# A change to a kernel

A Trainium2 kernel in raw Bass. Each change is traced through the code before it is run; then its result is given, and at the end why.

## The inputs

The reference program's inputs, by name, type and shape:

~~~text
x: float32 [12500, 64]
src: int32 [212500]
dst: int32 [212500]
edge_attr_64: float32 [212500, 64]
edge_weight: float32 [212500]
L0_gnn_Wf1: float32 [64, 64]
L0_gnn_bf1: float32 [64]
L0_gnn_Wf2: float32 [64, 64]
L0_gnn_bf2: float32 [64]
L0_gnn_Wl: float32 [64, 64]
L0_gnn_bl: float32 [64]
L0_gnn_gamma: float32 [64]
L0_gnn_beta: float32 [64]
L1_gnn_W1: float32 [64, 64]
L1_gnn_b1: float32 [64]
L1_gnn_W2: float32 [64, 64]
L1_gnn_b2: float32 [64]
~~~

## The kernel

This version passes the check below. Parts that the changes do not touch are left out, as marked.

~~~python
from contextlib import ExitStack
import concourse.bass as bass
from concourse import mybir
F32 = mybir.dt.float32
BF16 = mybir.dt.bfloat16
I32 = mybir.dt.int32
ALU = mybir.AluOpType
ACT = mybir.ActivationFunctionType
AX = mybir.AxisListType
P = 128
D = 64
T = 8
S = 4
# ... lines 14 to 20 left out
FAR = float(1 << 20)
CAPT = 18
CAP = CAPT * P
KEEP = 15 * P
STRIDE = CAP + T
RW = 3 * D + 4
RUN = 26
EXTRA = 30
# ... lines 29 to 39 left out
def program(nc, n_nodes, n_edges, x, x_t, src, dst, dst_next, dst_rows, firsts, group_dst, ew, rbf, w, out, wxh_rows, x1_rows, sorted_rows, q_block_row,
            seed_rows, rel_rows, region_rows, run_rows, key_rows, part_rows):
    NB, NBP, NG, NQ = sizes(n_nodes, n_edges)
    NT = NG * T
# ... lines 44 to 52 left out
    with ctx:
# ... lines 54 to 109 left out
        edges_space = sb("edges_space", [P, 11 * NT // 2])
        src_i, dst_i = (edges_space[:, k * NT:(k + 1) * NT].bitcast(I32) for k in range(2))
        ew_s = edges_space[:, 2 * NT:3 * NT]
        hi_s, lo_s, hi_d, lo_d, far = (
            edges_space[:, 3 * NT + k * (NT // 2):3 * NT + (k + 1) * (NT // 2)].bitcast(BF16) for k in range(5))
        meta_f = edges_space[:, 0:2 * NT].rearrange("p (n k) -> p n k", k=2)
        meta_b = edges_space[:, 0:2 * NT].bitcast(BF16).rearrange("p (n k) -> p n k", k=4)
        start_f = edges_space[:, 3 * NT + NT // 2:3 * NT + 3 * (NT // 2)]
        moved = edges_space[:, 2 * NT:2 * NT + NT // 2].bitcast(BF16)
        octet_blocks = edges_space[:, 2 * NT + NT // 2:2 * NT + NT // 2 + NG].bitcast(BF16).rearrange("p (g k) -> p g k", k=2)
# ... lines 120 to 125 left out
        node_iota = sb("node_iota", [P, 2])
        node_iota_i = sb("node_iota_i", [P, 2], I32)
        iota = sb("iota", [P, 2 * P], BF16)
        iota_rep = sb("iota_rep", [P, P, RUN], BF16)
        block_iota = sb("block_iota", [P, NB, T], BF16)
# ... lines 131 to 133 left out
        node_1, block_row, extra_row, flag_f, low, high, bad = (scalars[:, k:k + 1] for k in range(7))
        ident_b = sb("ident_b", [P, P], BF16)
        ones = sb("ones", [P, P], BF16)
        ones_f = sb("ones_f", [P, P])
        tri = sb("tri", [P, P], BF16)
        not_tri = sb("not_tri", [P, P], BF16)
# ... lines 140 to 180 left out
        below = spaces[0][:, NT:2 * NT]
        dst_rows_i = spaces[0][:, NT:NT + GH * T * P].bitcast(I32)
        FZ = (CAP - KEEP) // P * RW // 2
# ... lines 184 to 198 left out
            def step(ins):
                ins.then_inc(s, 1)
                n[0] += 1
                e.wait_ge(s, n[0])
# ... lines 203 to 212 left out
        def counting(layer, hi):
# ... lines 214 to 224 left out
            def vector(e):
# ... lines 226 to 232 left out
                with e.Fori(0, NG // (2 * HG)) as i:
                    for u in range(2):
                        e.wait_ge(c_mm[u], i + 1)
                        for n, of, to in ((NA, eighth, eighth_of), (8, place, place_of)):
                            tiles_ = of[:, bass.ds(i * (2 * HG * T) + u * HG * T, HG * T)]
                            last = e.tensor_tensor(
                                to[u][:, :, :, :],
                                tiles_.rearrange("p (g t) -> p g t", t=T).unsqueeze(2).broadcast_to([P, HG, n, T]),
                                iota[:, 0:n].unsqueeze(1).unsqueeze(3).broadcast_to([P, HG, n, T]), ALU.is_equal)
# ... lines 242 to 247 left out
                step(e.tensor_scalar(at_block, iota[0:M, 0:T], row_f[0:M, 0:1], None, ALU.is_equal))
                step(e.tensor_tensor(pair.rearrange("p (b t) -> p b t", t=T),
                                     ps_cnt[0:M, 0:8 * T].rearrange("p (b t) -> p b t", t=T),
                                     at_block[:, None, :].broadcast_to([M, 8, T]), ALU.mult))
                step(e.tensor_reduce(at_block, pair.rearrange("p (b t) -> p b t", t=T), AX.X, ALU.add))
                step(e.tensor_scalar(block_of, iota[0:M, 0:NA], row_f[0:M, 1:2], None, ALU.is_equal))
                step(e.tensor_tensor(spread.rearrange("p (a b) -> p a b", b=8),
                                     block_of.unsqueeze(2).broadcast_to([M, NA, 8]),
                                     at_block[:, None, :].broadcast_to([M, NA, 8]), ALU.mult))
                e.wait_ge(c_tot, 2)
                step(e.tensor_copy(cnt[0][:, :], ps_rank[:, 0:NB]))
                step(e.tensor_scalar(cnt[0][:, :], cnt[0][:, :], float(ROWS_Q - 1), None, ALU.add))
# ... lines 260 to 271 left out
                step(e.tensor_tensor(
                    q_cmp[:, :, :], a[:, None, :].broadcast_to([P, QC, NB]),
                    q_num[:, :].unsqueeze(2).broadcast_to([P, QC, NB]), ALU.is_le))
                step(e.tensor_reduce(q_blk[:, :], q_cmp[:, :, :], AX.X, ALU.add))
                step(e.tensor_copy(q_blk_i[:, :], q_blk[:, :]))
                step(e.tensor_tensor(b[:, :], a[:, :], cnt[0][:, :], ALU.subtract))
                step(e.tensor_scalar(run[:, :], b[:, :], float(ROWS_Q), None, ALU.mult))
# ... lines 279 to 298 left out
                    e.dma_start(q_block_row[0, :].rearrange("(c p) -> p c", p=P), q_blk_i[:, :]).then_inc(c_dma, 16)
                e.wait_ge(c_dma, 16)
                e.dma_start(q_row[:, :], q_block_row).then_inc(c_dma2, 16)
                e.wait_ge(c_dma2, 16)
            return vector, tensor, scalar
        first = stage_sems(1)
        s_const, s_in, s_x, s_zero, s_fill, s_d, s_pool, s_meta, s_ends, s_rel, s_bad, s_sum, s_keys, s_rep = (
            first(f"s_{k}") for k in ("const", "in", "x", "zero", "fill", "d", "pool", "meta", "ends", "rel", "bad", "sum", "keys",
                                      "rep"))
        w_f, w_b, w_add, w_hi, w_r1, w_mid, w_lo = (
            first(f"wxh_{k}") for k in ("f", "b", "add", "hi", "r1", "mid", "lo"))
        w_parts, r_out = first("wxh_parts"), first("rel_out")
        WX = 4
        w_ld = [first(f"wxh_ld{u}") for u in range(WX)]
        ps_wxh = [ps_f, ps_x]
        wxh_rest = [f_s[:, :, :], rest[:, :].rearrange("p (t d) -> p t d", d=D)]
        x_by_feature = [in_t[:, :], hid_t[:, :], *(window[:, u * T * P:(u + 1) * T * P].bitcast(F32) for u in range(2))]
        wxh_f = agg[:, :, :]
        fill = sorted_rows.rearrange("(c p r) w -> c p (r w)", p=P, r=FR)
        GN = NBP // T
        def set_up():
            memsets = ((ident, 0.0), (ident_b, 0.0), (ones, 1.0), (ones_f, 1.0), (zeros, 0.0), (shift, 0.0),
                       (eps, 1e-5), (sorted_i, 0), (local_i, 0), (near_i, 0))
            made = 3 + len(memsets) + 1
            with nc.Block() as block:
                @block.gpsimd
                def _(e):
                    e.iota(iota_i, pattern=[[1, 2 * P]], base=0, channel_multiplier=0).then_inc(s_pool, 1)
                    e.iota(node_iota_i[:, :], pattern=[[P, 2]], base=0, channel_multiplier=1).then_inc(s_pool, 1)
                    e.iota(q_num_i[:, :], pattern=[[P, QC]], base=0, channel_multiplier=1).then_inc(s_pool, 1)
                    for t, v in memsets:
                        e.memset(t[:, :], v).then_inc(s_pool, 1)
                    e.memset(before8[:, :, :], 1.0).then_inc(s_pool, 1)
                    e.wait_ge(s_pool, made)
                    for t in (ident, ident_b):
                        e.affine_select(out=t[:, :], in_=t[:, :], compare_op=ALU.not_equal, fill=1.0,
                                        base=0, pattern=[[-1, P]], channel_multiplier=1).then_inc(s_const, 1)
                    e.affine_select(out=shift[:, :], in_=shift[:, :], compare_op=ALU.not_equal, fill=1.0,
                                    base=EXTRA, pattern=[[-1, P]], channel_multiplier=1).then_inc(s_const, 1)
                    e.affine_select(out=tri[:, :], in_=ones[:, :], compare_op=ALU.is_gt, fill=0.0,
                                    base=0, pattern=[[1, P]], channel_multiplier=-1).then_inc(s_const, 1)
                    e.affine_select(out=before8[:, :, :], in_=before8[:, :, :], compare_op=ALU.is_gt, fill=0.0,
                                    base=0, pattern=[[1, T], [-1, T]], channel_multiplier=0).then_inc(s_const, 1)
                @block.sync
                def _(e):
                    e.dma_start(dst_rows_i[0:GP, :], dst_rows).then_inc(s_rel, 16)
                    e.dma_start(firsts_i[0:GP, :], firsts).then_inc(s_rel, 16)
                    e.dma_start(group_dst_i[:, :], group_dst.broadcast_to([P, 2 * NG])).then_inc(s_ends, 16)
                    for t, a in ((src_i, src), (dst_i, dst), (next_i, dst_next), (ew_s, ew)):
                        e.dma_start(t[:, :], a).then_inc(s_in, 16)
                    e.dma_start(xs[:, :, :], x.rearrange("(b p) d -> p b d", p=P)).then_inc(s_x, 16)
                    e.wait_ge(s_zero, 1)
                    regions = region_rows[0:(NB - 1) * STRIDE, :].rearrange("(b r) w -> b r w", r=STRIDE)[:, KEEP:CAP, :]
                    e.dma_start(regions.rearrange("b (p k) w -> p b (k w)", p=P),
                                fill_zeros[:, None, :].broadcast_to([P, NB - 1, FZ])).then_inc(s_fill, 16)
                    e.dma_start(region_rows[(NB - 1) * STRIDE:(NB - 1) * STRIDE + CAP, :].rearrange("(p c k) w -> p c (k w)", p=P, k=FZ // (RW // 2)),
                                fill_zeros[:, None, :].broadcast_to([P, CAPT // (FZ // (RW // 2)), FZ])).then_inc(s_fill, 16)
                    e.dma_start(run_rows[NB * CAP:NB * CAP + TAIL, :], fill_zeros[0:TAIL, 0:SW // 2].bitcast(BF16)).then_inc(s_fill, 16)
                    for g in range(GN):
                        e.wait_ge(w_lo, g + 1)
                        e.dma_start(part_rows[g * T * P:(g + 1) * T * P, :].rearrange("(b p) w -> p b w", p=P),
                                    wxh[:, g * T:(g + 1) * T, :, :].rearrange("p b c d -> p b (c d)")).then_inc(w_parts, 16)
                    e.wait_ge(s_fill, 48)
                    e.wait_ge(s_x, 16)
                    e.wait_ge(w_parts, 16 * GN)
                @block.scalar
                def _(e):
                    for k, a in w.items():
                        e.dma_start(wts[k][:, :], a).then_inc(w_b, 16)
                    def load(g):
                        if g >= WX:
                            e.wait_ge(w_f, g - WX + 1)
                        e.dma_start(x_by_feature[g % WX], x_t[g * P:(g + 1) * P, :]).then_inc(w_ld[g % WX], 16)
                    def high_part(g):
                        e.wait_ge(w_add, g + 1)
                        e.copy(wxh[:, g * T:(g + 1) * T, 0, :], wxh_f[:, g * T:(g + 1) * T, :]).then_inc(w_hi, 1)
                    def middle_part(g):
                        e.wait_ge(w_r1, g + 1)
                        e.copy(wxh[:, g * T:(g + 1) * T, 1, :], wxh_rest[g % 2]).then_inc(w_mid, 1)
                    for g in range(WX):
# ... lines 379 to 388 stand in the diff
                            load(g + WX)
# ... lines 390 to 398 stand in the diff
                    def products(g):
                        e.wait_ge(w_ld[g % WX], 16 * (g // WX + 1))
                        if g >= 2:
                            e.wait_ge(w_add, g - 1)
                        for k in range(T // 2):
                            last = e.matmul(ps_wxh[g % 2][:, k * P:(k + 1) * P], x_by_feature[g % WX][:, k * P:(k + 1) * P],
                                            wts["wl"][:, :], start=True, stop=True)
                        last.then_inc(w_f, 1)
                    products(0)
                    products(1)
                    e.wait_ge(s_const, 5)
                    e.wait_ge(s_bad, 1)
                    e.matmul(ps_h[:, P:2 * P], ones_f[:, :], diag[:, :], start=True, stop=True).then_inc(s_sum, 1)
                    for g in range(2, GN):
                        products(g)
                @block.vector
                def _(e):
                    e.memset(fill_zeros, 0.0).then_inc(s_zero, 1)
                    step = stepper(e, s_d)
                    e.wait_ge(s_pool, made)
                    step(e.tensor_copy(iota[:, :], iota_i))
                    step(e.tensor_copy(q_num[:, :], q_num_i[:, :]))
                    step(e.tensor_copy(node_iota[:, :], node_iota_i[:, :]))
                    e.wait_ge(s_ends, 16)
                    first, spread = (t[:, :] for t in group_ends)
                    step(e.tensor_copy(first, group_dst_i[:, 0:NG]))
                    step(e.tensor_copy(spread, group_dst_i[:, NG:2 * NG]))
                    step(e.tensor_tensor(spread, spread, first, ALU.subtract))
                    step(e.tensor_reduce(high, spread, AX.X, ALU.max))
                    step(e.tensor_scalar(flag_f, high, P - 0.5, None, ALU.is_lt))
                    step(e.tensor_scalar(first, first, float((NB - 1) * P), None, ALU.min))
                    step(e.tensor_copy(base_i[:, :], first))
                    e.wait_ge(s_rel, 32)
                    step(e.tensor_scalar(firsts_f[0:GP, :], firsts_i[0:GP, :], float((NB - 1) * P), None, ALU.min))
                    for h in range(GH):
                        group = slice(h * T * P, (h + 1) * T * P)
                        last = e.tensor_scalar(rel[0:GP, group], dst_rows_i[0:GP, group], firsts_f[0:GP, h:h + 1], None, ALU.subtract)
                    last.then_inc(s_rel, 1)
                    e.wait_ge(s_in, 64)
                    for a, hi, lo in ((src_i, hi_s, lo_s), (dst_i, hi_d, lo_d)):
                        step(e.tensor_scalar(shifted, a[:, :], 7, None, ALU.logical_shift_right))
                        step(e.tensor_copy(hi[:, :], shifted))
                        step(e.tensor_scalar(shifted, a[:, :], P - 1, None, ALU.bitwise_and))
                        step(e.tensor_copy(lo[:, :], shifted))
                    step(e.tensor_tensor(below, next_i, dst_i, ALU.is_lt))
                    e.sem_inc(s_keys, 1)
                    step(e.tensor_reduce(bad, below, AX.X, ALU.add))
                    e.wait_ge(s_const, 5)
                    e.tensor_scalar(diag[:, :], ident[:, :], bad, None, ALU.mult).then_inc(s_bad, 1)
                    def add(g):
                        e.wait_ge(w_f, g + 1)
                        e.tensor_tensor(wxh_f[:, g * T:(g + 1) * T, :], ps_wxh[g % 2].rearrange("p (t d) -> p t d", d=D),
                                        wts["bl"][:, None, :].broadcast_to([P, T, D]), ALU.add).then_inc(w_add, 1)
                    def rest_part(g):
                        blocks = slice(g * T, (g + 1) * T)
                        e.wait_ge(w_hi, g + 1)
                        if g >= 2:
                            e.wait_ge(w_lo, g - 1)
                        e.tensor_tensor(wxh_rest[g % 2], wxh_f[:, blocks, :], wxh[:, blocks, 0, :], ALU.subtract).then_inc(w_r1, 1)
                    def low_part(g):
                        blocks = slice(g * T, (g + 1) * T)
                        e.wait_ge(w_mid, g + 1)
                        e.tensor_tensor(wxh[:, blocks, 2, :], wxh_rest[g % 2], wxh[:, blocks, 1, :], ALU.subtract).then_inc(w_lo, 1)
                    e.wait_ge(w_b, 16 * len(w))
                    for g in range(GN + 2):
                        if g < GN:
                            add(g)
                        if 0 <= g - 1 < GN:
                            rest_part(g - 1)
                        if 0 <= g - 2 < GN:
                            low_part(g - 2)
                    grouped = lambda a: a.rearrange("p (g t) -> p g t", t=T)
                    e.wait_ge(s_sum, 1)
                    step(e.tensor_reduce(low, ps_h[:, P:2 * P], AX.X, ALU.max))
                    step(e.scalar_tensor_tensor(out=sorted_i[:, :], in0=low, scalar=0.5, in1=flag_f,
                                                op0=ALU.is_lt, op1=ALU.mult))
                    step(e.tensor_scalar(far[:, :], hi_s[:, :], float(NB), FAR, ALU.is_ge, ALU.mult))
# ... lines 476 to 488 stand in the diff
                    step(e.tensor_scalar(block_row, node_iota[:, 0:1], float(CAP), None, ALU.mult))
                    step(e.tensor_scalar(extra_row, node_iota[:, 0:1], float(EXTRA), float(RUN), ALU.is_lt, ALU.mult))
                    step(e.tensor_tensor(extra_row, extra_row, node_iota[:, 0:1], ALU.mult))
# ... lines 492 to 497 stand in the diff
            in_, d_, x_, u_ = (shared_sem(f"reload_{k}") for k in ("in", "d", "x", "u"))
            word = tmp_space[:, 0:NT].bitcast(I32)
            gate = only_if(flag_of(layer), False)
            with nc.Block() as block:
                @block.sync
                @gate
                def _(e):
                    for t, a in ((src_i, src), (dst_i, dst), (ew_s, ew)):
                        e.dma_start(t[:, :], a).then_inc(in_, 16)
                    e.wait_ge(in_, 48)
                    if layer == 0:
                        e.dma_start(wxh_rows.rearrange("(b p) d -> p b d", p=P), wxh_f).then_inc(x_, 16)
                        e.wait_ge(x_, 16)
                    if layer:
                        e.dma_start(x1_rows.rearrange("(b p) d -> p b d", p=P), x1[:, 0:NB, :]).then_inc(x_, 16)
                        e.wait_ge(x_, 16)
                @block.vector
                @gate
                def _(e):
                    step = stepper(e, d_)
                    e.wait_ge(in_, 48)
                    for a, hi, lo in ((src_i, hi_s, lo_s), (dst_i, hi_d, lo_d)):
                        step(e.tensor_scalar(word, a[:, :], 7, None, ALU.logical_shift_right))
                        step(e.tensor_copy(hi[:, :], word))
                        step(e.tensor_scalar(word, a[:, :], P - 1, None, ALU.bitwise_and))
                        step(e.tensor_copy(lo[:, :], word))
                    step(e.tensor_scalar(far[:, :], hi_s[:, :], float(NB), FAR, ALU.is_ge, ALU.mult))
                @block.scalar
                @gate
                def _(e):
                    if layer:
                        e.copy(agg[:, 0:NB, :], x1[:, 0:NB, :]).then_inc(u_, 1)
        def count_again(layer, hi):
            vector, tensor, scalar = counting(layer, hi)
            gate = only_if(flag_of(layer), False)
            with nc.Block() as block:
                block.vector(gate(vector))
                block.tensor(gate(tensor))
                block.scalar(gate(scalar))
        def messages(layer, hi, lo, idx, table):
            rows_, gathered_, rbf_ = (S, T, W), (S, T, D), (S, T * D)
            found = carve(layer, rows_, gathered_, rbf_)
            rows, gathered, rbf_s = found[0:S], found[S:2 * S], found[2 * S:3 * S]
            xg, sc = ([sem(f"m{layer}_{k}_{j}") for j in range(S)] for k in ("xg", "sc"))
            ld = [shared_sem(f"m_ld_{j}") for j in range(S)]
            pad = shared_sem("m_pad")
            gi, m, lo_w, oh, rk, bs, rn, ww, pr, pr2, c1, c2, c3, po, h1, si, f2, f1 = (
                shared_sem(f"m_{k}") for k in (
                    "gi", "m", "lo", "oh", "rk", "bs", "rn", "ww", "pr", "pr2", "c1", "c2", "c3", "po",
                    "h1", "si", "f2", "f1"))
            gate = only_if(flag_of(layer), False)
            passes = NG // S
            tiles = lambda i, j: bass.ds(i * (S * T) + j * T, T)
            def sync(e):
                r = rbf.rearrange("(b p) n -> b p n", p=P)
                with e.Fori(0, passes) as i:
                    for j in range(S):
                        e.wait_ge(h1, count_of(i, j, S))
                        own_part = slice(j % BATCH * T * D, (j % BATCH + 1) * T * D)
                        e.dma_start(rbf_s[j], r[bass.ds(i * (S // BATCH) + j // BATCH, 1), :, own_part]
                                    .rearrange("b p n -> (b p) n")).then_inc(ld[j], 16)
            def scalar(e):
                with e.Fori(0, passes) as i:
                    for j in range(S):
                        e.wait_ge(sc[j], i * (16 * T) + 16 * T)
                        e.copy(rows[j][:, :, D], lo[:, tiles(i, j)]).then_inc(lo_w, 1)
                        if layer == 0:
                            e.wait_ge(f2, count_of(i, j, 1))
                            e.wait_ge(h1, count_of(i, j))
                            e.activation(hid_t[:, :], ps_h[:, :], ACT.Silu, bias=wts["bf1"][:, 0:1]).then_inc(si, 1)
                if layer == 0:
                    e.copy(agg[:, :, :], xs[:, :, :])
            def tensor(e):
                with e.Fori(0, passes) as i:
                    for j in range(S):
                        e.wait_ge(rn, count_of(i, j, 1))
                        e.wait_ge(oh, count_of(i, j))
                        for t in range(T):
                            e.matmul(ps_rank[:, 0:NB], tri[:, :], onehot[j % 2][:, t, :],
                                     start=(t == 0), stop=(t == T - 1))
                        for t in range(T):
                            last = e.matmul(ps_cnt[:, 0:NB], ones[:, :], onehot[j % 2][:, t, :],
# ... lines 580 to 592 left out
            def vector(e):
                with e.Fori(0, passes) as i:
                    for j in range(S):
# ... lines 596 to 600 left out
                        e.tensor_tensor(onehot[j % 2][:, :, :], hi[:, at].unsqueeze(2).broadcast_to([P, T, NB]),
                                        iota[:, None, 0:NB].broadcast_to([P, T, NB]), ALU.is_equal).then_inc(oh, 1)
                        e.wait_ge(c3, count_of(i, j, 1))
                        e.tensor_tensor(same[:, :, :], hi[:, at].unsqueeze(2).broadcast_to([P, T, T]),
                                        hi[:, at].unsqueeze(1).broadcast_to([P, T, T]), ALU.is_equal).then_inc(c1, 1)
                        e.wait_ge(c1, count_of(i, j))
                        e.tensor_tensor(same[:, :, :], same[:, :, :], before8[:, :, :], ALU.mult).then_inc(c2, 1)
# ... lines 608 to 617 left out
                        e.tensor_tensor(masked[:, :, :], onehot[j % 2][:, :, :],
                                        base[:, None, :].broadcast_to([P, T, NB]), ALU.mult).then_inc(ww, 1)
# ... lines 620 to 635 left out
                        other = f_s[:, :, :] if layer == 0 else ew_s[:, at].unsqueeze(2).broadcast_to([P, T, D])
                        e.tensor_tensor(rows[j][:, :, 0:D], rows_in, other, ALU.mult).then_inc(m, 1)
# ... lines 638 to 692 left out
        def sorted_messages():
# ... lines 694 to 723 left out
            with nc.Block() as block:
# ... lines 725 to 749 left out
                def _(e):
                    seed(e, si, fe, hw, mw)
                    def hidden(i, j):
                        e.wait_ge(f2, count_of(i, j, 2))
                        e.wait_ge(h1, count_of(i, j))
                        e.activation(hid[j % 2][:, :], ps_hid[j % 2], ACT.Silu, bias=wts["bf1"][:, 0:1]).then_inc(si, 1)
                    def filters(i, j):
                        e.wait_ge(m, count_of(i, j, 2))
                        e.wait_ge(f2, count_of(i, j))
                        e.activation(filters_t[j % 2], ps_f[:, :], ACT.Identity, bias=wts["bf2_col"][:, 0:1]).then_inc(fe, 1)
                    def high_part(i, j):
                        e.wait_ge(sc[j], i * (16 * T) + 16 * T)
                        e.wait_ge(bk, count_of(i, j))
                        e.copy(rows_b[j][:, :, 0:D], msg).then_inc(hw, 1)
                    def middle_part(i, j):
                        e.wait_ge(r1, count_of(i, j))
                        e.copy(rows_b[j][:, :, D:2 * D], left).then_inc(mw, 1)
# ... lines 767 to 785 left out
                def _(e):
                    seed(e, rk, h1, f2, xw, bk)
                    empty = block_iota[:, :, :].rearrange("p n t -> p (n t)")[:, 0:PAIRS]
# ... lines 789 to 793 left out
                    def blocks(i, j):
                        e.wait_ge(ww, count_of(i, j, 1))
                        for t in range(0, T, TQ):
                            e.matmul(counts, not_tri[:, :], onehot_n((j + 1) % 2)[:, :, t:t + TQ], start=(t == 0), stop=False)
                        e.wait_ge(oh, count_of(i, j))
                        for t in range(0, T, TQ):
                            e.matmul(counts, tri[:, :], onehot_n(j % 2)[:, :, t:t + TQ], start=False, stop=(t + TQ == T))
# ... lines 801 to 804 left out
                        last = e.matmul(ps_pairs[0:NB, NB * TQ:PAIRS], block_of_octet[j % 2][:, 1, :], moved[:, tiles(i, j)],
# ... lines 806 to 844 left out
                    for t in range(0, T, TQ):
                        last = e.matmul(counts, not_tri[:, :], onehot_n((S - 1) % 2)[:, :, t:t + TQ],
# ... lines 847 to 851 left out
                def _(e):
                    seed(e, oh, ob, wi, c1, c2, c3, bs, ba, ww, pr, pr2, po, m, r1, lw, me)
                    def block_onehot(i, j):
                        e.wait_ge(rk, count_of(i, j, 1))
                        e.wait_ge(ww, count_of(i, j, 2))
                        e.tensor_tensor(onehot_n(j % 2), hi_s[:, tiles(i, j)].unsqueeze(1).broadcast_to([P, NB, T]),
                                        block_iota[:, :, :], ALU.is_equal).then_inc(oh, 1)
                        e.tensor_tensor(block_of_octet[j % 2][:, :, :], iota[:, None, 0:NB].broadcast_to([P, 2, NB]),
                                        octet_blocks[:, bass.ds(i * S + j, 1), :].rearrange("p g k -> p (g k)").unsqueeze(2)
                                        .broadcast_to([P, 2, NB]), ALU.is_equal).then_inc(ob, 1)
                    def node_window(i, j):
                        e.wait_ge(rl[j // BATCH], i * 16 + 16)
                        e.wait_ge(xw, count_of(i, j, 2))
                        e.tensor_scalar(window_t[:, j % 2, :], rel_of[j],
                                        node_iota[:, 0:1], None, ALU.is_equal).then_inc(wi, 1)
                    def earlier(i, j):
                        at = tiles(i, j)
                        e.wait_ge(c3, count_of(i, j, 1))
                        e.tensor_tensor(same[:, :, :], hi_s[:, at].unsqueeze(2).broadcast_to([P, T, T]),
                                        hi_s[:, at].unsqueeze(1).broadcast_to([P, T, T]), ALU.is_equal).then_inc(c1, 1)
                        e.wait_ge(sc[j], i * (16 * T) + 16 * T)
                        e.tensor_copy(rows_f[j][:, :, RW // 2 - 2:RW // 2], meta_f[:, at, :]).then_inc(me, 1)
                        e.wait_ge(c1, count_of(i, j))
                        e.tensor_tensor(same[:, :, :], same[:, :, :], before8[:, :, :], ALU.mult).then_inc(c2, 1)
                    def positions(i, j):
# ... lines 877 to 887 left out
                        e.tensor_tensor(masked_n, onehot_n(j % 2), base_ps.unsqueeze(2).broadcast_to([P, NB, T]),
                                        ALU.mult).then_inc(ww, 1)
# ... lines 890 to 895 left out
                        e.scalar_tensor_tensor(out=pos[j][:, :], in0=rank8[:, :], scalar=float(CAP), in1=start_f[:, tiles(i, j)],
                                               op0=ALU.min, op1=ALU.add).then_inc(po, 1)
                    def products(i, j):
# ... lines 899 to 901 left out
                        e.tensor_tensor(product, ps_x[:, :], filters_t[j % 2], ALU.mult).then_inc(m, 1)
                    def rest_part(i, j):
                        e.wait_ge(lw, count_of(i, j, 1))
                        e.wait_ge(hw, count_of(i, j))
                        e.tensor_tensor(left, msg, rows_b[j][:, :, 0:D], ALU.subtract).then_inc(r1, 1)
                    def low_part(i, j):
                        e.wait_ge(mw, count_of(i, j))
                        e.tensor_tensor(rows_b[j][:, :, 2 * D:3 * D], left, rows_b[j][:, :, D:2 * D],
                                        ALU.subtract).then_inc(lw, 1)
# ... lines 911 to 936 left out
                    step(e.tensor_scalar(flag_f, high, float(CAP) + 0.5, None, ALU.is_lt))
                    step(e.scalar_tensor_tensor(out=local_i[:, :], in0=low, scalar=float(KEEP) - 0.5, in1=flag_f,
                                                op0=ALU.is_gt, op1=ALU.mult))
# ... lines 940 to 964 left out
        valid = edges_space[:, KW + NB * CAPT + NB:KW + NB * CAPT + NB + NB * RUN // 2].bitcast(BF16).rearrange(
            "p (c r) -> p c r", r=RUN)
        spare = edges_space[:, KW + NB * CAPT + NB + NB * RUN // 2:11 * NT // 2]
        x1_parts = tmp_space[:, 0:NB * PARTS * D // 2].bitcast(BF16).rearrange("p (b c d) -> p b c d", c=PARTS, d=D)
        by_part = lambda ps: ps[:, 0:PARTS * D].rearrange("p (c d) -> p d c", c=PARTS)
        def region_sums():
# ... lines 971 to 985 left out
            chosen, not_past = (a[0:NB, b:b + NB * EXTRA].rearrange("p (c n) -> p c n", n=EXTRA)
# ... lines 987 to 1000 left out
            with nc.Block() as block:
# ... lines 1002 to 1004 left out
                def _(e):
                    for b in range(NB):
# ... lines 1007 to 1009 left out
                        e.dma_start(ring_f[b % R], region_rows[b * STRIDE:b * STRIDE + CAP, :].rearrange("(p t) w -> p (t w)", p=P)
# ... lines 1011 to 1013 left out
                def _(e):
                    for b in range(NB):
                        to = slice(b * CAPT, (b + 1) * CAPT)
                        e.wait_ge(ld[b % R], 16 * (b // R + 1))
                        e.copy(keys[:, :, to], ring_b[b % R][:, :, 3 * D:3 * D + 2].rearrange("p t k -> p k t")).then_inc(kc, 1)
                        e.copy(ew_k[:, to], ring_t[b % R][:, :, RW // 2 - 1]).then_inc(kd, 1)
                @block.tensor
                @gate
                def _(e):
                    for b in range(NB):
# ... lines 1024 to 1027 left out
                        if b == STARTS - 2:
                            e.wait_ge(d_, n_counts)
                            e.matmul(ps_rank[0:NB, 0:NB], tri[0:NB, 0:NB], extras_b, start=True, stop=True)
                            e.matmul(ps_cnt[:, 0:NB], ones[0:NB, :], extras_b, start=True, stop=True).then_inc(tot, 1)
                        if b == LOOKUP:
                            e.wait_ge(d_, n_starts)
                            e.matmul(ps_table[:, 0:2 * NB], zeros[0:NB, :], iota[0:NB, 0:2 * NB], start=True, stop=False)
                            for c in range(NB):
                                e.matmul(ps_table[0:EXTRA, 2 * c:2 * c + 2], chosen[:, c, :], firsts[:, c, :],
# ... lines 1037 to 1048 left out
                def _(e):
                    step = stepper(e, d_)
                    e.memset(keys[:, :, NB * CAPT:KW], 0.0)
                    def pair_counts():
                        step(e.tensor_reduce(by_octet, ps_pairs[0:NB, 0:NB * TQ].rearrange("p (n t) -> p n t", t=TQ), AX.X, ALU.add))
                        step(e.tensor_scalar(late, ps_pairs[0:NB, NB * TQ:PAIRS], -1.0, None, ALU.add))
                        step(e.tensor_tensor(late_blocks, block_iota[0:NB, :, :], late[:, None, :].broadcast_to([NB, NB, T]),
# ... lines 1056 to 1058 left out
                        step(e.tensor_scalar(late_counts, late_counts, -1.0, None, ALU.mult))
                    def counts():
# ... lines 1061 to 1069 left out
                        step(e.tensor_tensor(starts, a, pairs, ALU.subtract))
                        step(e.tensor_scalar(starts, starts, block_row[0:NB, :], None, ALU.add))
                        step(e.tensor_scalar(extras, pairs, (LEVELS + 1) * RUN + 0.5, 4.0 * EXTRA, ALU.is_gt, ALU.mult))
                        for k in range(LEVELS):
                            step(e.scalar_tensor_tensor(out=extras, in0=pairs, scalar=(k + 1) * RUN + 0.5, in1=extras,
                                                        op0=ALU.is_gt, op1=ALU.add))
                        step(e.tensor_copy(extras_b, extras))
                    def places_of_extras():
# ... lines 1078 to 1080 left out
                        step(e.tensor_scalar(near_i[:, :], high, EXTRA + 0.5, None, ALU.is_lt))
                        step(e.tensor_tensor(ends_, ranks, extras, ALU.add))
                        places_ = iota[0:NB, None, 0:EXTRA].broadcast_to([NB, NB, EXTRA])
                        step(e.tensor_tensor(chosen, places_, ranks.unsqueeze(2).broadcast_to([NB, NB, EXTRA]), ALU.is_ge))
                        step(e.tensor_tensor(not_past, places_, ends_.unsqueeze(2).broadcast_to([NB, NB, EXTRA]), ALU.is_lt))
                        step(e.tensor_tensor(chosen, chosen, not_past, ALU.mult))
                        step(e.tensor_copy(mains[:, :, 0], starts))
                        step(e.tensor_copy(mains[:, :, 1], pairs))
                        step(e.tensor_scalar(ranks, ranks, -1.0, float(RUN), ALU.add, ALU.mult))
                        step(e.tensor_tensor(firsts[:, :, 0], starts, ranks, ALU.subtract))
                        step(e.tensor_tensor(firsts[:, :, 1], pairs, ranks, ALU.add))
                    def lists():
                        e.wait_ge(tab, 1)
                        listed = ps_table[:, 0:2 * NB].rearrange("p (c k) -> p c k", k=2)
                        step(e.tensor_scalar(run_row, listed[:, :, 0], extra_row, None, ALU.add))
                        step(e.tensor_scalar(base[:, :], listed[:, :, 1], extra_row, None, ALU.subtract))
                        step(e.tensor_tensor(valid, iota[:, None, 0:RUN].broadcast_to([P, NB, RUN]),
                                             base[:, :].unsqueeze(2).broadcast_to([P, NB, RUN]), ALU.is_lt))
# ... lines 1099 to 1125 left out
        def split_x1():
# ... lines 1127 to 1134 left out
            with nc.Block() as block:
# ... lines 1136 to 1145 left out
                def _(e):
                    for k, (ps, a, b) in enumerate(halves):
                        e.wait_ge(kt, k + 1)
                        e.copy(across[:, a:b, :], ps[:, 0:(b - a) * (P // 2)].bitcast(BF16).rearrange("p (c q) -> p c q", q=P)
                               ).then_inc(ke, 1)
                    for c, at in enumerate(chunks):
                        e.copy(x1_parts[:, at, 0, :], x1[:, at, :]).then_inc(h_, 1)
                        if c:
                            e.wait_ge(r_, c)
                            e.copy(x1_parts[:, chunks[c - 1], 1, :], agg[:, chunks[c - 1], :]).then_inc(m_, 1)
                    e.wait_ge(r_, len(chunks))
                    e.copy(x1_parts[:, chunks[-1], 1, :], agg[:, chunks[-1], :]).then_inc(m_, 1)
                @block.gpsimd
                @gate
                def _(e):
                    for c, at in enumerate(chunks):
                        e.wait_ge(h_, c + 1)
                        e.tensor_tensor(agg[:, at, :], x1[:, at, :], x1_parts[:, at, 0, :], ALU.subtract).then_inc(r_, 1)
                @block.vector
                @gate
                def _(e):
                    for c, at in enumerate(chunks):
                        e.wait_ge(m_, c + 1)
                        e.tensor_tensor(x1_parts[:, at, 2, :], agg[:, at, :], x1_parts[:, at, 1, :], ALU.subtract).then_inc(l_, 1)
# ... lines 1170 to 1176 left out
        def source_rows():
# ... lines 1178 to 1180 left out
            key_bc = [spaces[1][:, u * (CAP // 2):(u + 1) * (CAP // 2)].bitcast(BF16) for u in range(KB)]
            at = KB * CAP // 2
# ... lines 1183 to 1198 left out
            with nc.Block() as block:
# ... lines 1200 to 1202 left out
                def _(e):
                    def load(b):
                        if b >= KB:
                            e.wait_ge(oh, 2 * (b - KB) + 2)
                        e.dma_start(key_bc[b % KB], key_rows[b * CAPT:(b + 1) * CAPT, :].rearrange("(o t) p -> o (t p)", o=1)
                                    .broadcast_to([P, CAP])).then_inc(ld[b % KB], 16)
                    for b in range(KB):
                        load(b)
                    for b in range(NB):
# ... lines 1212 to 1215 left out
                        e.dma_start(run_rows[b * CAP:(b + 1) * CAP, :].rearrange("(p t) w -> p (t w)", p=P),
# ... lines 1217 to 1221 left out
                def _(e):
                    def select(n):
# ... lines 1224 to 1227 left out
                        e.tensor_scalar(which[n % 2], key_bc[b % KB][:, (n % 2) * U * P:(n % 2 + 1) * U * P], node_1, None,
                                        ALU.is_equal).then_inc(oh, 1)
                    def multiply(n):
# ... lines 1231 to 1234 left out
                        e.tensor_tensor(msg[n % 2], ps_rows[n % 2],
                                        ew_k[:, n * U:(n + 1) * U].unsqueeze(2).broadcast_to([P, U, D]),
                                        ALU.mult).then_inc(m, 1)
                    def low_part(n):
                        e.wait_ge(mw, n + 1)
                        to = rows_b[n // 2 % OB][:, half(n), :]
                        e.tensor_tensor(to[:, :, 2 * D:3 * D], left[n % 3], to[:, :, D:2 * D], ALU.subtract).then_inc(lw, 1)
# ... lines 1242 to 1264 left out
                def _(e):
                    def high_part(n):
                        b = n // 2
                        if n % 2 == 0:
# ... lines 1269 to 1272 left out
                            e.copy(rows_b[b % OB][:, :, 3 * D], keys[:, 1, b * CAPT:(b + 1) * CAPT]).then_inc(dw, 1)
                        e.wait_ge(m, n + 1)
                        e.copy(rows_b[b % OB][:, half(n), 0:D], msg[n % 2]).then_inc(hw, 1)
                    def middle_part(n):
                        e.wait_ge(r1, n + 1)
                        e.copy(rows_b[n // 2 % OB][:, half(n), D:2 * D], left[n % 3]).then_inc(mw, 1)
# ... lines 1279 to 1285 left out
                def _(e):
                    e.memset(flat[:, 0:OB * CAPT * SW // 2], 0.0).then_inc(z_, 1)
                    for n in range(NU):
# ... lines 1289 to 1291 left out
                        e.tensor_tensor(left[n % 3], msg[n % 2], rows_b[n // 2 % OB][:, half(n), 0:D],
                                        ALU.subtract).then_inc(r1, 1)
        def run_sums():
            own = stage_sems(1)
            R = 5
            size = RUN * SW // 2
            at = P * RUN + RUN
# ... lines 1299 to 1301 left out
            half = P * RUN // 2
            places = [spaces[1][:, u * half:(u + 1) * half].bitcast(BF16).rearrange("p (n t) -> p n t", t=RUN)
                      for u in range(2)]
            place = [spaces[1][:, 2 * half + u * (RUN // 2):2 * half + (u + 1) * (RUN // 2)].bitcast(BF16) for u in range(2)]
# ... lines 1306 to 1309 left out
            with nc.Block() as block:
# ... lines 1311 to 1313 left out
                def _(e):
                    def gather(c):
# ... lines 1316 to 1318 left out
                        e.indirect_dma_start(
                            out=ring_d[c % R], out_offset=None, in_=run_rows,
                            in_offset=bass.IndirectOffsetOnAxis(ap=run_row[:, c:c + 1], axis=0),
                            bounds_check=NB * CAP, oob_is_err=False).then_inc(xg[c % R], 16)
# ... lines 1323 to 1331 left out
                def _(e):
# ... lines 1333 to 1336 left out
                    for c in range(NB):
# ... lines 1338 to 1340 left out
                        e.tensor_tensor(place[c % 2], ring_b[c % R][:, :, 3 * D], valid[:, c, :], ALU.mult).then_inc(pl, 1)
# ... lines 1342 to 1344 left out
                        e.tensor_tensor(places[c % 2], place[c % 2].unsqueeze(1).broadcast_to([P, P, RUN]),
# ... lines 1346 to 1351 left out
                def _(e):
                    for c in range(NB):
# ... lines 1354 to 1356 left out
                        for t in range(RUN):
                            last = e.matmul(ps_sum[c % 4][:, 0:PARTS * D], places[c % 2][:, :, t],
                                            ring_b[c % R][:, t, 0:PARTS * D], start=(t == 0), stop=(t == RUN - 1))
                        last.then_inc(mm, 1)
        def reduce_rows(layer):
# ... lines 1362 to 1386 left out
            with nc.Block() as block:
# ... lines 1388 to 1401 left out
                def _(e):
                    seed(e, p1, p2, ev, n=LOADS)
                    def first_part(i, u):
                        e.wait_ge(ld[u], i * 16 + 16)
                        e.wait_ge(mm, pair(i, 2 * u + 1, 2 * LOADS))
                        e.copy(parts[u][0], data[u]).then_inc(p1, 1)
                    def second_part(i, u):
                        e.wait_ge(r1, slot(i, u))
                        e.wait_ge(r1_v, slot(i, u))
                        e.copy(parts[u][1], left[u]).then_inc(p2, 1)
                    def take_sums(i, u):
                        e.wait_ge(ac, group(i, 4 * u + 3, 8))
                        e.wait_ge(mm, pair(i, 2 * u + 1))
                        e.copy(sums[u % 2], slot_sums(u)).then_inc(ev, 1)
# ... lines 1416 to 1431 left out
                def _(e):
                    seed(e, r1, n=LOADS)
                    seed(e, ac, n=4 * LOADS)
                    def first_part(i, u):
                        e.wait_ge(p3, slot(i, u, LOADS))
                        e.wait_ge(p1, slot(i, u))
                        e.tensor_tensor(left[u][:, pool_tiles, :], data[u][:, pool_tiles, :],
                                        parts[u][0][:, pool_tiles, :], ALU.subtract).then_inc(r1, 1)
# ... lines 1440 to 1477 left out
                def _(e):
                    seed(e, oh, n=2 * LOADS)
                    seed(e, p3, r1_v, n=LOADS)
                    def first_part(i, u):
                        e.wait_ge(p3, slot(i, u, LOADS))
                        e.wait_ge(p1, slot(i, u))
                        e.tensor_tensor(left[u][:, vector_tiles, :], data[u][:, vector_tiles, :],
                                        parts[u][0][:, vector_tiles, :], ALU.subtract).then_inc(r1_v, 1)
                    def rows_onehot(i, u, k):
                        e.wait_ge(mm, pair(i, 2 * u + k, 2))
                        place = q_rows[u][:, 2 * k:2 * k + 2, :, D:D + 1]
                        e.tensor_tensor(q_onehot[k],
                                        place.rearrange("p q t w -> p (q t) w").broadcast_to([P, 2 * TQ, P]),
                                        iota[:, None, 0:P].broadcast_to([P, 2 * TQ, P]), ALU.is_equal).then_inc(oh, 1)
                    def sums_of(i, u, ahead):
# ... lines 1493 to 1495 left out
                        e.tensor_tensor(parts[u][2], left[u], parts[u][1], ALU.subtract).then_inc(p3, 1)
# ... lines 1497 to 1505 left out
        def center(e, step, at):
# ... lines 1507 to 1509 left out
            step(e.tensor_scalar(mean, mean, 1.0 / D, None, ALU.mult))
            return e.tensor_tensor(a, a, mean.unsqueeze(2).broadcast_to([P, n, D]), ALU.subtract)
        def sum_squares(e, at):
            return e.tensor_reduce(stat[0][:, at], tmp[:, at, :], AX.X, ALU.add)
        def root(e, at):
            return e.activation(stat[1][:, at], stat[0][:, at], ACT.Sqrt, scale=1.0 / D, bias=eps[:, 0:1])
        def scale(e, step, to, at):
            step(e.reciprocal(stat[0][:, at], stat[1][:, at]))
            by = stat[0][:, at].unsqueeze(2).broadcast_to([P, at.stop - at.start, D])
            return e.tensor_tensor(to[:, at, :], agg[:, at, :], by, ALU.mult)
# ... lines 1520 to 1526 left out
        def node_update():
# ... lines 1528 to 1534 left out
            with nc.Block() as block:
# ... lines 1536 to 1577 left out
                def _(e):
                    step = stepper(e, g_)
                    for c, at in enumerate(chunks):
# ... lines 1581 to 1583 left out
                        step(e.tensor_tensor(a, a, bc(wts["gamma"], at), ALU.mult))
# ... lines 1585 to 1607 left out
        def node_mlp():
# ... lines 1609 to 1614 left out
            with nc.Block() as block:
# ... lines 1616 to 1661 left out
                def _(e):
                    def hidden(g):
# ... lines 1664 to 1668 left out
                        e.activation(hid_t[:, :], ps_h[:, :], ACT.Relu, bias=wts["b1"][:, 0:1]).then_inc(re, 1)
# ... lines 1670 to 1687 left out
        count_again(0, hi_s)
        messages(0, hi_s, lo_s, dst_i, wxh_rows)
# ... lines 1690 to 1697 left out
        count_again(1, hi_d)
        messages(1, hi_d, lo_d, src_i, x1_rows)
        reduce_rows(1)
        node_mlp()
def kernel(x, src, dst, edge_attr_64, edge_weight, L0_gnn_Wf1, L0_gnn_bf1, L0_gnn_Wf2, L0_gnn_bf2, L0_gnn_Wl,
# ... lines 1703 to 1708 left out
    NB, NBP, NG, NQ = sizes(n_nodes, n_edges)
# ... lines 1710 to 1763 left out
    run_rows = nc.dram_tensor("run_rows", (NB * CAP + TAIL, SW), BF16).ap()
# ... lines 1765 to 1771 left out
~~~

## The check

Each version is built for the chip and then run in the instruction-level simulator with its race detector on. The run must end, and the outputs must be finite and agree with the reference within bounds. A version can fail by a data race, a semaphore race, a deadlock, NaN or inf, wrong values, a read of memory that it has not written, or a refusal by the build. The simulator fills memory that was never written with NaN and refuses most reads of bytes that still belong to an earlier tile.

## Change 1, to the kernel above

~~~diff
--- before.py
+++ after.py
@@ -379,10 +379,6 @@
                         load(g)
                     e.wait_ge(s_rel, 33)
                     e.dma_start(rel_rows.rearrange("(q n) p -> q (n p)", n=GH * T), rel[0:GP, :]).then_inc(r_out, 16)
-                    e.wait_ge(s_keys, 1)
-                    e.activation(meta_b[:, :, 0], lo_s, ACT.Identity, bias=1.0).then_inc(s_meta, 1)
-                    e.activation(meta_b[:, :, 1], lo_d, ACT.Identity, bias=1.0).then_inc(s_meta, 1)
-                    e.copy(meta_f[:, :, 1], ew_s).then_inc(s_meta, 1)
                     for g in range(GN):
                         high_part(g)
                         if g + WX < GN:
@@ -390,9 +386,13 @@
                         if g:
                             middle_part(g - 1)
                     middle_part(GN - 1)
+                    e.wait_ge(s_keys, 1)
+                    e.copy(meta_f[:, :, 1], ew_s).then_inc(s_meta, 1)
+                    e.activation(meta_b[:, :, 0], lo_s, ACT.Identity, bias=1.0).then_inc(s_rep, 1)
+                    e.activation(meta_b[:, :, 1], lo_d, ACT.Identity, bias=1.0).then_inc(s_rep, 1)
                     e.copy(iota_rep[:, :, :], iota[:, 1:P + 1].unsqueeze(2).broadcast_to([P, P, RUN])).then_inc(s_rep, 1)
                     e.wait_ge(r_out, 16)
-                    e.wait_ge(s_rep, 1)
+                    e.wait_ge(s_rep, 3)
                 @block.tensor
                 def _(e):
                     e.wait_ge(w_b, 16 * len(w))
@@ -476,13 +476,6 @@
                     first_blocks = grouped(hi_d[:, :])[:, :, 0:1]
                     step(e.tensor_tensor(grouped(below), grouped(hi_d[:, :]), first_blocks.broadcast_to([P, NG, T]),
                                          ALU.not_equal))
-                    e.wait_ge(s_meta, 3)
-                    step(e.scalar_tensor_tensor(out=moved, in0=hi_s, scalar=1.0, in1=below, op0=ALU.add, op1=ALU.mult))
-                    last_blocks = grouped(hi_d[:, :])[:, :, T - 1:T]
-                    step(e.tensor_copy(octet_blocks[:, :, 0:1], first_blocks))
-                    step(e.scalar_tensor_tensor(out=octet_blocks[:, :, 1:2], in0=last_blocks, scalar=1.0,
-                                                in1=grouped(below)[:, :, T - 1:T], op0=ALU.add, op1=ALU.mult))
-                    step(e.tensor_scalar(octet_blocks[:, :, 1:2], octet_blocks[:, :, 1:2], -1.0, None, ALU.add))
                     step(e.tensor_copy(block_iota[:, :, :], iota[:, 0:NB].unsqueeze(2).broadcast_to([P, NB, T])))
                     step(e.tensor_tensor(not_tri[:, :], ones[:, :], tri[:, :], ALU.subtract))
                     step(e.tensor_scalar(node_1, node_iota[:, 0:1], 1.0, None, ALU.add))
@@ -492,6 +485,13 @@
                     step(e.tensor_scalar(start_f, hi_s, float(NB), float(STRIDE), ALU.min, ALU.mult))
                     step(e.tensor_scalar(low, node_iota[:, 0:1], T / FAR, None, ALU.mult))
                     step(e.scalar_tensor_tensor(out=start_f, in0=far, scalar=low, in1=start_f, op0=ALU.mult, op1=ALU.add))
+                    e.wait_ge(s_meta, 1)
+                    step(e.scalar_tensor_tensor(out=moved, in0=hi_s, scalar=1.0, in1=below, op0=ALU.add, op1=ALU.mult))
+                    last_blocks = grouped(hi_d[:, :])[:, :, T - 1:T]
+                    step(e.tensor_copy(octet_blocks[:, :, 0:1], first_blocks))
+                    step(e.scalar_tensor_tensor(out=octet_blocks[:, :, 1:2], in0=last_blocks, scalar=1.0,
+                                                in1=grouped(below)[:, :, T - 1:T], op0=ALU.add, op1=ALU.mult))
+                    step(e.tensor_scalar(octet_blocks[:, :, 1:2], octet_blocks[:, :, 1:2], -1.0, None, ALU.add))
                     step(e.memset(onehot[1][:, :, :], 0.0))
                     step(e.memset(ps_rank[:, NB * TQ:NB * (TQ + 1)], 0.0))
         def reload(layer):
~~~

### Trace

1. The diff, hunk by hunk.
   - Scalar queue, first removal: `e.wait_ge(s_keys, 1)`, the two `meta_b` activations (reading `lo_s`, `lo_d`) and the `meta_f` copy (reading `ew_s`) leave the place before the `high_part` loop.
   - Scalar queue, addition: the group returns after `middle_part(GN - 1)`. The `ew_s` copy comes first and increments `s_meta`. The activations now increment `s_rep`, and the closing wait becomes `s_rep` 3.
   - Vector queue, removal: `e.wait_ge(s_meta, 3)`, `moved` and three `octet_blocks` steps leave the place after `below`.
   - Vector queue, addition: they return after the `start_f` steps, with the wait at `s_meta` 1.

2. Layout of `edges_space` in fp32 columns. `src_i` is 0..NT, `dst_i` is NT..2NT and `ew_s` is 2NT..3NT. The bf16 arrays take NT/2 each: `hi_s` 3NT..3.5NT, `lo_s` 3.5NT..4NT, `hi_d` 4NT..4.5NT, `lo_d` 4.5NT..5NT, `far` 5NT..5.5NT. `meta_f` and `meta_b` cover 0..2NT. `start_f` is `3 * NT + NT // 2:3 * NT + 3 * (NT // 2)`, so 3.5NT..4.5NT: exactly `lo_s` and `hi_d`. `moved` is 2NT..2.5NT and `octet_blocks` starts at 2.5NT, both inside `ew_s`.

3. Can the scalar queue deadlock at its new place? `s_keys` is raised by Vector before its `add` loop. `middle_part(GN - 1)` needs `w_r1` at GN, which Vector's loop gives at trip g = GN. Vector waits on `s_meta` only after that loop. The trips g = 0, 1, a middle one and GN + 1 keep their old waits. No cycle arises.

4. Semaphore counts. `s_meta` receives one increment and is awaited at 1. `s_rep` receives two activations plus `iota_rep`, all from one engine, and is awaited at 3, the total. No wait can be met by a different subset of increments.

5. Do the moved meta writes hit bytes still being read? They write 0..2NT, over `src_i` and `dst_i`. The last Vector reader is `step(e.tensor_tensor(below, next_i, dst_i, ALU.is_lt))`, which completes through its step wait before `e.sem_inc(s_keys, 1)`. Closed by `e.wait_ge(s_keys, 1)`.

6. Does `moved` destroy `ew_s` before it is copied? The copy carries the `s_meta` increment and Vector awaits 1 before `moved`. The Trainium skill's PSUM page states that engine-attached updates fire on completion, so the copy has finished reading. That pair is ordered.

7. Which ordering went away with `e.wait_ge(s_meta, 3)`? Before, it stood ahead of `start_f`, so both activations had finished reading `lo_s` and `lo_d`. Now Vector issues `step(e.tensor_scalar(start_f, hi_s, float(NB), float(STRIDE), ALU.min, ALU.mult))` with no wait on the activations. Its latest tie to the scalar queue is `w_mid` at GN, in `low_part(GN - 1)`, raised by `middle_part(GN - 1)`. The `lo_s` activation follows that on the scalar queue and increments only `s_rep`, which Vector never awaits in this block. The `s_sum` wait comes from Tensor's `diag` product and carries nothing about it.

8. Is there an opposite order, the activation waiting for or being awaited by `start_f`? The activation waits on `s_keys` 1, raised far earlier, and `start_f` increments only `s_d`. So the activation's read of 3.5NT..4NT and `start_f`'s write there have no order in either direction. Even the later `s_meta` 1 stands after both `start_f` steps and comes from the copy ahead of the activations. This is a data race on SBUF, whatever the timing; if `start_f` lands first, the keys in `meta_b[:, :, 0]` are garbage too.

9. `lo_d` at 4.5NT..5NT is outside `start_f`, so the second activation is unaffected.

10. What do the moved `octet_blocks` steps read? `first_blocks` and `last_blocks` are views of `hi_d`, 4NT..4.5NT, the upper half of `start_f`. After `start_f` is written those bytes are fp32 row starts read as bf16 halves. Both octet columns are therefore wrong on every schedule. `moved` itself reads `hi_s` and `below`, untouched by `start_f`.

11. Operands and space: the same instructions with the same operands, so no new legality question and no growth.

12. Ranking. Two faults exist: the unordered `lo_s` pair in this set-up block, and the wrong `octet_blocks`. The missing edge is present on every schedule and the race detector meets it during set-up, before any comparison. The forecast is a data race between the scalar read of `lo_s` and the Vector write of `start_f`.

Verdict before the run: it fails with a data race (chance of passing: 3 in 100).

### Result

The version failed with a data race.

~~~text
RaceCondition: Single-core race (core 0)
WRITE(edges_space) without proper synchronization with prior op READ(edges_space) which is Activation instruction #55, but this WRITE is only synchronized with Activation instructions through #53.
Prior Instruction I-214 : ACT Activation out=[dt.bfloat16@edges_space_set:[[18304, 128], [4, 1664]]] in=[dt.bfloat16@edges_space_set+11648:[[18304, 128], [1, 1664]], 1, 1, 0] func=ActivationFunctionType.Identity  update:S[stage1_13]++1
Current Instruction I-466 : DVE TensorScalarPtr wait:S[stage1_5]>=31 out=[dt.float32@edges_space_set+5824:[[9152, 128], [1, 1664]]] in=[dt.bfloat16@edges_space_set+9984:[[18304, 128], [1, 1664]], 98, 2312] op0=AluOpType.min reverse0=False op1=AluOpType.mult reverse1=False apply_transpose=False is_tensor_scalar_addr=False is_scalar_tensor_tensor=False is_tensor_tensor_scan=False negate_second_output=False  update:S[stage1_5]++1
~~~

## Trying a fix

Steps 7, 8 and 10 found it. Activation #55 (I-214, `stage1_13`, the fourteenth name, `s_rep`) reads `lo_s` at bf16 11648; I-466 writes `start_f` at fp32 5824, the same bytes. Needed: `s_rep` at 2 before `start_f`, and the `octet_blocks` steps reading `hi_d` ahead of it.

~~~diff
--- before.py
+++ after.py
@@ -483,7 +483,4 @@
                     step(e.tensor_scalar(extra_row, node_iota[:, 0:1], float(EXTRA), float(RUN), ALU.is_lt, ALU.mult))
                     step(e.tensor_tensor(extra_row, extra_row, node_iota[:, 0:1], ALU.mult))
-                    step(e.tensor_scalar(start_f, hi_s, float(NB), float(STRIDE), ALU.min, ALU.mult))
-                    step(e.tensor_scalar(low, node_iota[:, 0:1], T / FAR, None, ALU.mult))
-                    step(e.scalar_tensor_tensor(out=start_f, in0=far, scalar=low, in1=start_f, op0=ALU.mult, op1=ALU.add))
                     e.wait_ge(s_meta, 1)
                     step(e.scalar_tensor_tensor(out=moved, in0=hi_s, scalar=1.0, in1=below, op0=ALU.add, op1=ALU.mult))
@@ -493,4 +490,8 @@
                                                 in1=grouped(below)[:, :, T - 1:T], op0=ALU.add, op1=ALU.mult))
                     step(e.tensor_scalar(octet_blocks[:, :, 1:2], octet_blocks[:, :, 1:2], -1.0, None, ALU.add))
+                    e.wait_ge(s_rep, 2)
+                    step(e.tensor_scalar(start_f, hi_s, float(NB), float(STRIDE), ALU.min, ALU.mult))
+                    step(e.tensor_scalar(low, node_iota[:, 0:1], T / FAR, None, ALU.mult))
+                    step(e.scalar_tensor_tensor(out=start_f, in0=far, scalar=low, in1=start_f, op0=ALU.mult, op1=ALU.add))
                     step(e.memset(onehot[1][:, :, :], 0.0))
                     step(e.memset(ps_rank[:, NB * TQ:NB * (TQ + 1)], 0.0))
~~~

Both activations complete before `start_f` is written, and the octet columns read `hi_d` while it still holds block numbers. `s_rep` at 2 counts exactly the two activations; the `iota_rep` increment follows them on one queue. The scalar queue needs nothing from Vector after its `add` loop, so no cycle arises. `moved` still waits for the `ew_s` copy. The remaining risk is an overlap in left-out lines, which seems small. Chance of passing: 93 in 100.

The patched version passed the check.

The pass confirms the missing order of `lo_s` against `start_f`; the patched version was not run on a chip, and the `octet_blocks` move was not tested alone. It cures the fault but adds more order than needed. "Needed: `s_rep` at 2" is false: `start_f` covers `lo_s` and `hi_d`, not `lo_d`, so 1 suffices. Given up is overlap with the `lo_d` activation. Placing the `lo_s` activation before the `ew_s` copy would let `s_meta` 1 cover it.

## Why change 1 failed

The rule comes from the message: a write needs a synchronisation that covers another engine's earlier read of the same bytes. Before the change, `e.wait_ge(s_meta, 3)` ahead of `start_f` gave it, and the octet steps stood ahead too.

A chip would be harmed: the overview page says engines run in parallel unless semaphores order them, so the keys can be read after overwriting. Apart from timing, `hi_d` is overwritten before the octet steps read it.

The trace in hindsight. The forecast was right. Step 7 decided it, naming the dropped wait and the activation against `start_f`; step 8 confirmed that no later wait orders the pair, and both hold. The message confirms the last tie of step 7, since synchronisation ends before the activation. Step 10's second fault, octet columns read from an overwritten `hi_d`, was never reached by a run; the patched version does not have it, because `start_f` now stands after those steps. The remark in step 10 that `start_f` leaves `below` untouched assumes the allocation of `spaces`, which is not printed.

To carry over. When a wait is lowered or moved later, check each instruction that has lost order by it, whether left in front of the wait or behind it at the lower count. Look for writes into bytes that the instructions no longer awaited, or the moved readers, still read, also through aliased views, and for reads or writes of bytes that those instructions write.
